# Routed expert scatter-adds: completion tracking split over two semaphores, with the wait on the neighbouring tile decided by where the expert changes

A Trainium2 kernel in raw Bass, reviewed for correctness before it was run.

## The reference

~~~python
import numpy as np
import jax
import jax.numpy as jnp
def _softmax(x, axis=-1):
    return jax.nn.softmax(x, axis=axis)
def _gelu(x):
    return jax.nn.gelu(x, approximate=True)
def _silu(x):
    return jax.nn.silu(x)
def _sigmoid(x):
    return jax.nn.sigmoid(x)
def _layernorm(x, axis=-1, eps=1e-05):
    m = jnp.mean(x, axis=axis, keepdims=True)
    v = jnp.var(x, axis=axis, keepdims=True)
    return (x - m) / jnp.sqrt(v + eps)
def _scatter_add(tgt, idx, src, axis=0):
    return tgt.at[idx].add(src)
def _segment_sum(src, seg, n):
    return jax.ops.segment_sum(src, seg, n)
kernel_name = 'mk_xattn_ffn_d1_seqx_r4_ad2f57'
def setup_inputs(seed: int=0):
    np.random.seed(seed)
    _w = jnp.asarray
    def _rec_inputs():
        import jax
        import jax.numpy as jnp
        _rk = jax.random.key(seed)
        x = 7.22e-05 + 1 * jax.random.normal(jax.random.fold_in(_rk, 1), (4, 512, 512), jnp.float32)
        _lenS = 512 - jax.random.randint(jax.random.fold_in(_rk, 7), (4,), 0, max(1, 512 // 4) + 1, jnp.int32)
        _lenS2 = 512 - jax.random.randint(jax.random.fold_in(_rk, 8), (4,), 0, max(1, 512 // 4) + 1, jnp.int32)
        _ctx_2048P = jax.random.normal(jax.random.fold_in(_rk, 11), (4, 16, 512), jnp.float32)
        _ctx_2048c = jax.random.dirichlet(jax.random.fold_in(_rk, 511), 0.3 * jnp.ones((16,), jnp.float32), (4, 512))
        _ctx_2048t = jnp.einsum('bsk,bkd->bsd', _ctx_2048c, _ctx_2048P)
        _ctx_2048t = _ctx_2048t * jax.lax.rsqrt(jnp.mean(jnp.square(_ctx_2048t)) + 1e-12) * 0.953939
        ctx_2048 = -0.000514642 + 1.00011 * (_ctx_2048t + 0.3 * jax.random.normal(jax.random.fold_in(_rk, 611), (4, 512, 512), jnp.float32))
        return (x, ctx_2048)
    x, ctx_2048 = _rec_inputs()
    def _L0_xattn_setup():
        import jax, jax.numpy as jnp
        import numpy as np
        D_MODEL = 512
        NUM_HEADS = 16
        HEAD_DIM = D_MODEL // NUM_HEADS
        def _fq_sym(x, axis):
            s = jnp.max(jnp.abs(x), axis=axis, keepdims=True) / 127.0
            s = jnp.maximum(s, 1e-08)
            q = jnp.clip(jnp.round(x / s), -127.0, 127.0) * s
            return x + jax.lax.stop_gradient(q - x)
        def _fq_unsigned(x, axis):
            s = jnp.max(x, axis=axis, keepdims=True) / 255.0
            s = jnp.maximum(s, 1e-08)
            q = jnp.clip(jnp.round(x / s), 0.0, 255.0) * s
            return x + jax.lax.stop_gradient(q - x)
        key = jax.random.key(seed)
        ks = jax.random.split(key, 8)
        B, N, M, C = (2, 512, 128, D_MODEL)
        return {'x': jax.random.normal(ks[0], (B, N, C), jnp.float32), 'cond': jax.random.normal(ks[1], (B, M, C), jnp.float32), 'Wq': jax.random.normal(ks[2], (C, C), jnp.float32) * 0.02, 'bq': jnp.zeros((C,), jnp.float32), 'Wkv': jax.random.normal(ks[3], (C, 2 * C), jnp.float32) * 0.02, 'bkv': jnp.zeros((2 * C,), jnp.float32), 'Wp': jax.random.normal(ks[4], (C, C), jnp.float32) * 0.02, 'bp': jnp.zeros((C,), jnp.float32)}
    _L0_xattn_all = _L0_xattn_setup()
    _L0_xattn_in = {k: v for k, v in _L0_xattn_all.items() if k in ('Wq', 'bq', 'Wkv', 'bkv', 'Wp', 'bp')}
    del _L0_xattn_all
    def _L0_ffn_setup():
        import jax, jax.numpy as jnp
        import numpy as np
        B, S, D = (2, 512, 512)
        I = 256
        E = 32
        K = 4
        NS = 1
        ALPHA = 7.0
        def _clamped_swiglu(x, wg, wu, wd):
            g = jnp.clip(x @ wg.T, -ALPHA, ALPHA)
            u = jnp.clip(x @ wu.T, -ALPHA, ALPHA)
            return jax.nn.silu(g) * u @ wd.T
        key = jax.random.key(seed)
        ks = jax.random.split(key, 9)
        s = 0.02
        return {'hidden': jax.random.normal(ks[0], (B, S, D), jnp.float32), 'router_w': jax.random.normal(ks[1], (E, D), jnp.float32) * s, 'expert_bias': jax.random.normal(ks[2], (E,), jnp.float32) * s, 'gate_w': jax.random.normal(ks[3], (E, I, D), jnp.float32) * s, 'up_w': jax.random.normal(ks[4], (E, I, D), jnp.float32) * s, 'down_w': jax.random.normal(ks[5], (E, D, I), jnp.float32) * s, 'shared_gate_w': jax.random.normal(ks[6], (NS * I, D), jnp.float32) * s, 'shared_up_w': jax.random.normal(ks[7], (NS * I, D), jnp.float32) * s, 'shared_down_w': jax.random.normal(ks[8], (D, NS * I), jnp.float32) * s}
    _L0_ffn_all = _L0_ffn_setup()
    _L0_ffn_in = {k: v for k, v in _L0_ffn_all.items() if k in ('router_w', 'expert_bias', 'gate_w', 'up_w', 'down_w', 'shared_gate_w', 'shared_up_w', 'shared_down_w')}
    del _L0_ffn_all
    return {'x': x, 'ctx_2048': ctx_2048, 'L0_xattn_Wq': _L0_xattn_in['Wq'], 'L0_xattn_bq': _L0_xattn_in['bq'], 'L0_xattn_Wkv': _L0_xattn_in['Wkv'], 'L0_xattn_bkv': _L0_xattn_in['bkv'], 'L0_xattn_Wp': _L0_xattn_in['Wp'], 'L0_xattn_bp': _L0_xattn_in['bp'], 'L0_ffn_router_w': _L0_ffn_in['router_w'], 'L0_ffn_expert_bias': _L0_ffn_in['expert_bias'], 'L0_ffn_gate_w': _L0_ffn_in['gate_w'], 'L0_ffn_up_w': _L0_ffn_in['up_w'], 'L0_ffn_down_w': _L0_ffn_in['down_w'], 'L0_ffn_shared_gate_w': _L0_ffn_in['shared_gate_w'], 'L0_ffn_shared_up_w': _L0_ffn_in['shared_up_w'], 'L0_ffn_shared_down_w': _L0_ffn_in['shared_down_w']}
def reference(x, ctx_2048, L0_xattn_Wq, L0_xattn_bq, L0_xattn_Wkv, L0_xattn_bkv, L0_xattn_Wp, L0_xattn_bp, L0_ffn_router_w, L0_ffn_expert_bias, L0_ffn_gate_w, L0_ffn_up_w, L0_ffn_down_w, L0_ffn_shared_gate_w, L0_ffn_shared_up_w, L0_ffn_shared_down_w):
    import jax
    import jax.numpy as jnp
    def _L0_xattn_ref(x, cond, Wq, bq, Wkv, bkv, Wp, bp):
        import jax, jax.numpy as jnp
        import numpy as np
        D_MODEL = 512
        NUM_HEADS = 16
        HEAD_DIM = D_MODEL // NUM_HEADS
        def _fq_sym(x, axis):
            s = jnp.max(jnp.abs(x), axis=axis, keepdims=True) / 127.0
            s = jnp.maximum(s, 1e-08)
            q = jnp.clip(jnp.round(x / s), -127.0, 127.0) * s
            return x + jax.lax.stop_gradient(q - x)
        def _fq_unsigned(x, axis):
            s = jnp.max(x, axis=axis, keepdims=True) / 255.0
            s = jnp.maximum(s, 1e-08)
            q = jnp.clip(jnp.round(x / s), 0.0, 255.0) * s
            return x + jax.lax.stop_gradient(q - x)
        B, N, C = x.shape
        H, hd = (NUM_HEADS, HEAD_DIM)
        q = (x @ Wq + bq).reshape(1, B * N, H, hd)
        kv = (cond @ Wkv + bkv).reshape(1, -1, 2, H, hd)
        k, v = (kv[:, :, 0], kv[:, :, 1])
        scale = 1.0 / np.sqrt(hd).astype(np.float32)
        q = jnp.transpose(q * scale, (0, 2, 1, 3))
        k = jnp.transpose(k, (0, 2, 1, 3))
        v = jnp.transpose(v, (0, 2, 1, 3))
        q = _fq_sym(q, axis=-1)
        k = _fq_sym(k, axis=-1)
        v = _fq_sym(v, axis=2)
        attn = jnp.einsum('bhqd,bhkd->bhqk', q, k)
        attn = jax.nn.softmax(attn.astype(jnp.float32), axis=-1)
        attn = _fq_unsigned(attn, axis=-1)
        out = jnp.einsum('bhqk,bhkd->bhqd', attn, v)
        out = jnp.transpose(out, (0, 2, 1, 3)).reshape(B, N, C)
        return out @ Wp + bp
    def _L0_ffn_ref(hidden, router_w, expert_bias, gate_w, up_w, down_w, shared_gate_w, shared_up_w, shared_down_w):
        import jax, jax.numpy as jnp
        import numpy as np
        B, S, D = (2, 512, 512)
        I = 256
        E = 32
        K = 4
        NS = 1
        ALPHA = 7.0
        def _clamped_swiglu(x, wg, wu, wd):
            g = jnp.clip(x @ wg.T, -ALPHA, ALPHA)
            u = jnp.clip(x @ wu.T, -ALPHA, ALPHA)
            return jax.nn.silu(g) * u @ wd.T
        Bb, Ss, Dd = hidden.shape
        flat = hidden.reshape(-1, Dd)
        T = flat.shape[0]
        logits = flat @ router_w.T
        scores = jnp.sqrt(jax.nn.softplus(logits))
        _, idx = jax.lax.top_k(scores + expert_bias, K)
        topv = jnp.take_along_axis(scores, idx, axis=1)
        topv = topv / (topv.sum(axis=-1, keepdims=True) + 1e-20)
        probs = jnp.zeros((T, E), flat.dtype).at[jnp.arange(T)[:, None], idx].set(topv)
        def body(acc, xs):
            wg, wu, wd, p = xs
            return (acc + p[:, None] * _clamped_swiglu(flat, wg, wu, wd), None)
        out, _ = jax.lax.scan(body, jnp.zeros_like(flat), (gate_w, up_w, down_w, probs.T))
        out = out + _clamped_swiglu(flat, shared_gate_w, shared_up_w, shared_down_w)
        return out.reshape(Bb, Ss, Dd)
    x = x + _L0_xattn_ref(_layernorm(x, axis=-1), ctx_2048, L0_xattn_Wq, L0_xattn_bq, L0_xattn_Wkv, L0_xattn_bkv, L0_xattn_Wp, L0_xattn_bp)
    x = x + _L0_ffn_ref(_layernorm(x, axis=-1), L0_ffn_router_w, L0_ffn_expert_bias, L0_ffn_gate_w, L0_ffn_up_w, L0_ffn_down_w, L0_ffn_shared_gate_w, L0_ffn_shared_up_w, L0_ffn_shared_down_w)
    return x
_drawn_inputs = setup_inputs
def setup_inputs(seed=0):
    import zlib
    import numpy as np
    out = dict(_drawn_inputs(seed))
    spreads = {'L0_xattn_bq': (0.0, 0.8), 'L0_xattn_bkv': (0.0, 0.1), 'L0_xattn_bp': (0.0, 0.1)}
    factors = {'L0_xattn_Wq': 8.0,
     'L0_ffn_router_w': 3.509,
     'L0_ffn_expert_bias': 8.0,
     'L0_ffn_gate_w': 3.322,
     'L0_ffn_up_w': 3.257,
     'L0_ffn_down_w': 3.252}
    for name, (base, spread) in spreads.items():
        noise = np.random.default_rng([zlib.crc32(name.encode()), seed]).standard_normal(out[name].shape)
        drawn = base * np.exp(spread * noise) if base else spread * noise
        out[name] = jnp.asarray(drawn.astype(out[name].dtype))
    for name, factor in factors.items():
        out[name] = (out[name] * factor).astype(out[name].dtype)
    return out
~~~

## The kernel before

This version passed the check below.

Parts that the change does not touch are left out, as marked.

~~~python
import math
from contextlib import ExitStack
import concourse.bass as bass
from concourse import mybir
F32 = mybir.dt.float32
BF16 = mybir.dt.bfloat16
F16 = mybir.dt.float16
I32 = mybir.dt.int32
U32 = mybir.dt.uint32
I8 = mybir.dt.int8
U8 = mybir.dt.uint8
U16 = mybir.dt.uint16
ACT = mybir.ActivationFunctionType
ALU = mybir.AluOpType
AX = mybir.AxisListType
P = 128
ROUND = 1.5 * 2.0 ** 23
def attention_and_experts(nc, x, ctx_in, wq, wkv, wp, biases, bv, router, ebias, moe_w, out):
    T, D = x.shape
    TK = ctx_in.shape[0]
    DC = D // P
    HD = 32
    H = D // HD
    TT = T // P
    KT = TK // P
    GK = KT // DC
    E = router.shape[1] // DC
    I = D // 2
    TOP = 4
    EW = moe_w.shape[2]
    HALF = TK // 2
    LAG = 7
    BEHIND = 3
    OUT_AT = (9, 10, 11, 13, 14)
    NS = 4
    SURE = T * TOP // P
    RT = SURE + E
    NT = RT + 8
    RING = 8
    FREE_RING = 5
    SHARED = TT
    LIST_AT = (9, 10, 11, 12)
    AHEAD = 2
    SHARED_PIECES = 4
    SHARED_AT = (5, 6, 7, 8)
    QSCALE = 1.0 / math.sqrt(HD)
    LN255 = math.log(255.0)
    EPS = 1e-5
    PAIR = 2 * H
    xn2_dram = nc.dram_tensor("xn2_dram", (T, D + E), F32, kind="Internal").ap()
    xn_dram = nc.dram_tensor("xn_dram", (T, D), F32, kind="Internal").ap()
    with ExitStack() as es:
        def sb(name, shape, dt):
            return es.enter_context(nc.sbuf_tensor(name, shape, dt))
        psS = [es.enter_context(nc.psum_tensor(f"psS{c}", [P, HALF], F32)) for c in range(2)]
        psAV = [es.enter_context(nc.psum_tensor(f"psAV{c}", [P, D], F32)) for c in range(2)]
        psT = es.enter_context(nc.psum_tensor("psT", [P, D], F32))
        psP = es.enter_context(nc.psum_tensor("psP", [P, D], F32))
# ... lines 59 to 73 left out
        WORDS = 50900
# ... lines 75 to 105 left out
        Z = [cut(H) for _ in range(2)]
        x1_stats = cut(8)
        x1_sum, x1_squares, minus_mean = x1_stats[:, 0:1], x1_stats[:, 1:2], x1_stats[:, 2:3]
        M = cut(2 * NS)
        NB = cut(NS)
# ... lines 111 to 131 left out
        S = [cut(TK) for _ in range(NS)]
# ... lines 133 to 142 left out
        MU = 4
# ... lines 144 to 149 left out
        hT = [cut(I).rearrange("p (c t) -> p c t", c=I // P) for _ in range(2)]
        y_all = cut(MU * D)
        y = [y_all[:, l * D:(l + 1) * D] for l in range(MU)]
        assert at[0] <= 12 * TK // 2
        absl, ex, u, lnu, inv, score, sel, full, prod, share = (
            cut(TT * E).rearrange("p (t e) -> p t e", t=TT) for _ in range(10))
        onehot = [cut(TT * E).rearrange("p (t e) -> p t e", t=TT) for _ in range(TOP)]
        maskb = cut(TT * E // 2, BF16)
        top8 = cut(TT * 8).rearrange("p (t k) -> p t k", t=TT)
        top8i = cut(TT * 8, U32).rearrange("p (t k) -> p t k", t=TT)
        topf = cut(TT * TOP).rearrange("p (t k) -> p t k", t=TT)
        slotf, slot_n = (cut(TOP * TT).rearrange("p (k t) -> p k t", k=TOP) for _ in range(2))
        slot_i = cut(TOP * TT // 2, F16).rearrange("p (k t) -> p k t", k=TOP)
        share_sum = cut(TT)
        tiles_of, ends, base, ones_e = cut(E), cut(E), cut(E), cut(E)
        ends_i = cut(E, I32)
        extraf = cut(1)
        extra_sb = cut(1, I32)
        ends_col = cut(1)
        passed_hot = cut(NT // 2, BF16)
        te_sb = cut(NT, I32)
        pad_of, token_id = cut(NT), cut(TT)
        rows_sb = cut(NT, I32)
        tile_rows = [cut(1, I32) for _ in range(MU)]
        next_rows = [cut(1, I32) for _ in range(MU)]
        kept_all = cut(MU)
        kept = [kept_all[:, l:l + 1] for l in range(MU)]
        share_last = cut(1)
        turned_at = shared_w
        blocks = [turned_at[:, i * D:(i + 1) * D].rearrange("p (c t b) -> p c t b", c=DC, t=4) for i in range(2)]
        xT_routed = [turned_at[:, (2 + i) * D:(3 + i) * D].rearrange("p (c t) -> p c t", c=DC) for i in range(MU)]
        assert (2 + MU) * D <= EW
        assert at[0] <= (H * TK + KT * D) // 2
        ring = cut(RING * EW)
        lists = ring[:, FREE_RING * EW:RING * EW]
        place_words, named_words = TT * P // 2, TT * NT // 2
        place_hot = [lists[:, i * place_words:(i + 1) * place_words].bitcast(F16).rearrange("p (t i) -> p t i", t=TT)
                     for i in range(2)]
        lists = lists[:, 2 * place_words:]
        named = [lists[:, i * named_words:(i + 1) * named_words].bitcast(F16).rearrange("p (t n) -> p t n", t=TT)
# ... lines 190 to 193 left out
        def bank_of(k):
            return psAV[0][:] if isinstance(k, int) and k <= AHEAD else bankT
        bankH = psP[:, 0:I]
        bankG = (psS[0][:, 0:D], psS[0][:, D:2 * D])
        bankY = (psS[1][:, 0:D], psS[1][:, D:2 * D])
        bankR = psAV[0][:]
        bankX = psAV[1][:]
        bankL = psAV[0][:, 0:NT]
        def sem(name):
            return es.enter_context(nc.semaphore(name))
# ... lines 204 to 216 left out
        constants_ready = sem("constants_ready")
        down_mm = sem("down_mm")
        exp_done = sem("exp_done")
        gu_mm = sem("gu_mm")
# ... lines 221 to 234 left out
        logits_cp = sem("logits_cp")
        passed = sem("passed")
        probs_ready = sem("probs_ready")
        q8_ready = sem("q8_ready")
# ... lines 239 to 287 left out
        xn_in = sem("xn_in")
        y_ready = sem("y_ready")
        s_top = sem("r_top")
        r_totals = sem("r_totals")
# ... lines 292 to 296 left out
        share_stored = sem("share_stored")
        share_kept = sem("share_kept")
        last_kept = sem("last_kept")
        te_ready = sem("te_ready")
        rows_ready = sem("rows_ready")
        tile_rows_ready = sem("tile_rows_ready")
        next_rows_ready = sem("next_rows_ready")
        shared_in = sem("shared_in")
        expert_there = sem("expert_there")
        context_in = [sem(f"context_in_{i}") for i in range(4)]
        half_max = [sem(f"half_max_{i}") for i in range(2)]
        keys_moved = [sem(f"keys_moved_{i}") for i in range(2)]
        ln_ag = sem("ln_ag")
        ln_bn = sem("ln_bn")
        mean_ready = sem("mean_ready")
        x1_squared = sem("x1_squared")
        ln_root = [sem(f"ln_root_{i}") for i in range(2)]
        expert_in = [sem(f"expert_in_{i}") for i in range(RING)]
        added = sem("added")
        own_in = [sem(f"own_in_{i}") for i in range(MU)]
        probs_moved = [sem(f"probs_moved_{i}") for i in range(NS)]
        queries_moved = [sem(f"queries_moved_{i}") for i in range(2)]
        minus_ready = sem("minus_ready")
        scores_made = [sem(f"scores_made_{i}") for i in range(2)]
        tokens_in = [sem(f"tokens_in_{i}") for i in range(4)]
        y_stored = [sem(f"y_stored_{i}") for i in range(2)]
        def due(value):
            return not isinstance(value, int) or value > 0
        def apart(eng, value):
            if not isinstance(value, int):
                eng.sem_inc(passed, 1)
        def there(t):
            return not isinstance(t, int) or 0 <= t < TT
        def within(n):
            return not isinstance(n, int) or 0 <= n < TT * H
        block = es.enter_context(nc.Block())
        def bc(ap, n):
            return ap.unsqueeze(2).to_broadcast([P, ap.shape[1], n])
        def hv(ap):
            return ap.rearrange("p (h d) -> p h d", h=H)
        def query_bank(t):
            return psS[1][:, D:2 * D] if isinstance(t, int) and t == 0 else psP[:]
        def pe_query(pe, t, stage):
            if not there(t):
                return
            if stage == 0:
                pe.wait_ge(xn_in, 16 * (t + 1))
# ... lines 344 to 364 left out
        def pe_finish(pe, t, stage, bank):
            if not there(t):
                return
            if stage == 0:
                pe.wait_ge(attn_done, t + 1)
                pe.wait_ge(query_ev, t + 3 if not isinstance(t, int) else min(t + 3, TT))
                for c in range(DC):
                    last = nc.tensor.transpose(psT[:, c * P:(c + 1) * P], an[:, c * P:(c + 1) * P], ident[:])
# ... lines 373 to 384 left out
        def pe_route(pe, t, stage):
            if not there(t):
                return
            if stage == 0:
                pe.wait_ge(xn2_ready, t + 1)
                pe.wait_ge(attn_ev, t + 2 if not isinstance(t, int) else min(t + 2, TT))
                for c in range(DC):
                    last = nc.tensor.transpose(psT[:, c * P:(c + 1) * P], xn2[:, c * P:(c + 1) * P], ident[:])
                last.then_inc(router_tr, 1)
            else:
                pe.wait_ge(router_ev, t + 1)
                pe.wait_ge(q8_ready, t + 4 if not isinstance(t, int) else min(t + 4, TT))
                for c in range(DC):
                    last = nc.tensor.matmul(psP[:, 0:E], xn2T[:, c, :], router_sb[:, c, :],
# ... lines 399 to 505 left out
        def dve_scale(dve, t):
            if not there(t):
                return
            dve.wait_ge(query_mm, t + 1)
            nc.vector.tensor_reduce(amax, hv(query_bank(t)), AX.X, ALU.max, apply_absolute_value=True).then_inc(q_amax, 1)
        def dve_whole(dve, t, p):
            if not there(t):
# ... lines 513 to 572 left out
        def pool_scale(pool, t, p):
            pool.wait_ge(q_amax, t + 1)
            apart(pool, t + 1)
            nc.gpsimd.tensor_scalar(sq[p], amax, QSCALE / 127.0, 1e-8, ALU.mult, ALU.max).then_inc(q_scale, 1)
            pool.wait_ge(q_scale, t + 1)
            apart(pool, t + 1)
# ... lines 579 to 706 left out
        def pool_constants(pool):
# ... lines 708 to 714 left out
            pool.wait_ge(r_iota, 5)
            nc.gpsimd.tensor_copy(count[:], count_i[:]).then_inc(r_iota, 1)
            nc.gpsimd.tensor_copy(part[:], part_i[:]).then_inc(r_iota, 1)
            pool.wait_ge(r_iota, 7)
            nc.gpsimd.tensor_copy(count_h[:], count[:]).then_inc(r_iota, 1)
        def pe_tokens(pe, k, l):
            pe.wait_ge(own_in[l], 16 * (k // MU + 1))
# ... lines 722 to 730 left out
        def pe_hidden(pe, k, o):
# ... lines 732 to 741 left out
            last.then_inc(h_tr, 1)
        def pe_up(pe, k, o, w, seen=None, xo=None):
            pe.wait_ge(xT_ready, (k if seen is None else seen) + 1)
            if due(k - 1):
                pe.wait_ge(gu_ready, k - 1)
# ... lines 747 to 749 left out
        def pe_down(pe, k, o, w):
            pe.wait_ge(hT_ready, k + 1)
            if due(k - 1):
                pe.wait_ge(y_ready, k - 1)
            for c in range(I // P):
                last = nc.tensor.matmul(bankY[o], hT[o][:, c, :], w(DC * 2 * I + c * D, D),
                                        start=(c == 0), stop=(c == I // P - 1))
            last.then_inc(down_mm, 1)
        def act_tokens(act, k, o):
            act.wait_ge(tokens_tr, k + 1)
# ... lines 760 to 762 left out
        def act_hidden(act, k, o):
            act.wait_ge(h_tr, k + 1)
            if due(k - 1):
                act.wait_ge(down_mm, k - 1)
            nc.scalar.activation(hT[o].rearrange("p c t -> p (c t)"), bankH, ACT.Copy).then_inc(hT_ready, 1)
        def act_silu(act, k, o):
# ... lines 769 to 772 left out
        def dve_gate(dve, k, o):
            dve.wait_ge(gu_mm, k + 1)
            if due(k - 1):
                dve.wait_ge(silu_ready, k - 1)
            nc.vector.tensor_scalar(gu[o], bankG[o], 7.0, -7.0, ALU.min, ALU.max).then_inc(gu_ready, 1)
        def dve_hid(dve, k, o):
            dve.wait_ge(silu_ready, k + 1)
# ... lines 780 to 831 left out
        def pe_ends(pe):
            pe.wait_ge(r_ends, 1)
            nc.tensor.transpose(bankX[0:E, E:E + P], ends, ident[:]).then_inc(r_totals, 1)
        def pe_experts(pe):
            pe.wait_ge(r_ends, 2)
# ... lines 837 to 844 left out
        def act_early_out(act, k):
            o = k % 2
            act.wait_ge(down_mm, k + 1)
            if k >= 2:
                act.wait_ge(y_stored[o], 16 * (k // 2))
            nc.scalar.activation(y[o], bankY[o], ACT.Copy).then_inc(y_ready, 1)
        def act_early(act):
            for l in range(PAIR):
# ... lines 853 to 883 left out
        def dve_early(dve):
# ... lines 885 to 890 left out
            v_ = nc.vector
            def gate(k):
                dve_gate(dve, k, k % 2)
            def hidden(k):
# ... lines 895 to 911 left out
            dve.wait_ge(r_exp, 1)
            v_.tensor_scalar(u, ex, 1.0, None, ALU.add).then_inc(r_plus, 1)
            dve.wait_ge(r_plus, 1)
            then(v_.tensor_scalar(full, u, -1.0, None, ALU.add))
# ... lines 916 to 927 left out
            for t in range(TT):
                v_.max(top8[:, t, :], sel[:, t, :]).then_inc(s_top, 1)
            hidden(2)
            dve.wait_ge(s_top, TT)
# ... lines 932 to 941 left out
            then(v_.tensor_tensor(onehot[2], grid, topf[:, :, 2:3].to_broadcast([P, TT, E]), ALU.is_equal))
            gate(4)
            then(v_.tensor_tensor(full, full, onehot[2], ALU.add))
            then(v_.tensor_tensor(onehot[3], grid, topf[:, :, 3:4].to_broadcast([P, TT, E]), ALU.is_equal))
# ... lines 946 to 948 left out
            then(v_.tensor_tensor(prod, score, full, ALU.mult))
            gate(5)
            then(v_.tensor_reduce(share_sum, prod, AX.X, ALU.add))
            hidden(5)
            then(v_.tensor_scalar(share_sum, share_sum, 1e-20, None, ALU.add))
            then(v_.reciprocal(share_sum, share_sum))
            v_.tensor_tensor(share, prod, share_sum.unsqueeze(2).to_broadcast([P, TT, E]), ALU.mult).then_inc(share_ready, 1)
            then(v_.memset(ones_e, 1.0))
            dve.wait_ge(r_totals, 1)
            then(v_.tensor_scalar(tiles_of, bankX[:, 0:E], 1.0 / P, (P - 1.0) / P - 0.5 + 0.5 / P, ALU.mult, ALU.add))
            then(v_.tensor_scalar(tiles_of, tiles_of, ROUND, ROUND, ALU.add, ALU.subtract))
            v_.tensor_tensor_scan(ends, ones_e, tiles_of, 0.0, ALU.mult, ALU.add).then_inc(r_ends, 1)
            dve.wait_ge(r_ends, 1)
            then(v_.tensor_tensor(base, ends, tiles_of, ALU.subtract))
            then(v_.tensor_scalar(base, base, float(P), None, ALU.mult))
            gate(6)
            then(v_.tensor_tensor(sel, bankR.rearrange("p (t e) -> p t e", t=TT),
                                  base.unsqueeze(1).to_broadcast([P, TT, E]), ALU.add))
# ... lines 967 to 971 left out
            then(v_.tensor_tensor(prod, onehot[2], sel, ALU.mult))
            gate(7)
            then(v_.tensor_reduce(slotf[:, 2, :], prod, AX.X, ALU.add))
            hidden(7)
# ... lines 976 to 981 left out
            def name_of(j, half):
                if j >= 2:
                    dve.wait_ge(listed, j - 1)
                for t in range(half * TT // 2, (half + 1) * TT // 2):
                    last = v_.tensor_scalar(named[j % 2][:, t, :], count[:, 0:NT], slot_n[:, j, t:t + 1],
                                            token_id[:, t:t + 1], ALU.is_equal, ALU.mult)
                last.then_inc(list_made, 1)
# ... lines 989 to 995 left out
            for j in range(TOP):
                gate(8 + j)
                hidden(8 + j)
                name_of(j, 0)
                name_of(j, 1)
                place_of(j)
                if j == 0:
                    dve.wait_ge(r_totals, 2)
                    then(v_.tensor_copy(ends_col[0:E, :], bankX[0:E, E:E + 1]))
                    v_.tensor_scalar(passed_hot[0:E, :], count[0:E, 0:NT], ends_col[0:E, :], None, ALU.is_ge).then_inc(r_ends, 1)
            gate(12)
            hidden(12)
            dve.wait_ge(listed, TOP)
            then(v_.tensor_scalar(pad_of, bankL, 0.0, 2.0 * T, ALU.is_equal, ALU.mult))
            v_.scalar_tensor_tensor(rows_sb, bankL, -1.0, pad_of, ALU.add, ALU.add).then_inc(rows_ready, 1)
            then(v_.tensor_scalar(extraf, ends[:, E - 1:E], 0.5, -SURE / 2.0 + 0.25, ALU.mult, ALU.add))
            then(v_.tensor_scalar(extraf, extraf, ROUND, ROUND, ALU.add, ALU.subtract))
            then(v_.tensor_scalar(extraf, extraf, 0.0, None, ALU.max))
            v_.tensor_copy(extra_sb, extraf).then_inc(r_extra, 1)
            v_.tensor_copy(ends_i, ends).then_inc(r_extra, 1)
            gate(13)
            hidden(13)
            dve.wait_ge(r_totals, 3)
            v_.tensor_scalar(te_sb, bankX[:, E + P:E + P + NT], E - 1.0, None, ALU.min).then_inc(te_ready, 1)
            gate(14)
            hidden(14)
            gate(15)
            hidden(15)
        def load_expert(sp, e, s, piece):
            words = slice(piece * EW // 2, (piece + 1) * EW // 2)
            sp.dma_start(ring[:, s * EW + words.start:s * EW + words.stop], moe_w[e, :, words]).then_inc(expert_in[s], 16)
        def sp_early(sp):
            def tokens(k):
                sp.dma_start(xg[k % MU][:, 0:D], rows(xn2_dram, k)[:, 0:D]).then_inc(own_in[k % MU], 16)
            for l in range(PAIR):
                sp_step(sp, TT // 2, l)
                if l == 5:
                    for k in range(AHEAD):
                        sp.wait_ge(tokens_tr, k + 1)
                        tokens(k + MU)
            sp.wait_ge(x1_stored, 16 * TT)
            sp.wait_ge(xn2_stored, 16 * TT)
# ... lines 1038 to 1050 left out
            for s in range(FREE_RING):
                sp.wait_ge(expert_in[s], 32)
                sp.sem_inc(expert_there, 1)
            sp.wait_ge(listed, TOP)
            for s in range(FREE_RING, RING):
                for piece in range(2):
                    load_expert(sp, s, s, piece)
        def sp_experts(sp):
            for s in range(FREE_RING, RING):
                sp.wait_ge(expert_in[s], 32)
                sp.sem_inc(expert_there, 1)
            sp.wait_ge(r_extra, 2)
            for e in range(RING, E):
                s = e % RING
                done = sp.value_load(ends_i[0:1, e - RING:e - RING + 1], min_val=0, max_val=RT) + SHARED
                sp.wait_ge(down_mm, done)
                apart(sp, done)
                load_expert(sp, e, s, 0)
                if e > RING:
                    sp.wait_ge(expert_in[(e - 1) % RING], 32 * ((e - 1) // RING + 1))
                    sp.sem_inc(expert_there, 1)
                sp.wait_ge(down_mm, done + 1)
                apart(sp, done)
                load_expert(sp, e, s, 1)
            sp.wait_ge(expert_in[(E - 1) % RING], 32 * ((E - 1) // RING + 1))
            sp.sem_inc(expert_there, 1)
        def sp_end(sp):
            extra = sp.value_load(extra_sb[0:1, 0:1], min_val=0, max_val=E // 2)
            end = extra * 2 + (SHARED + SURE)
            sp.wait_ge(added, 16 * (extra * 2 + SURE))
            apart(sp, end)
        FIRST = SHARED // MU
        BY_PE = MU - 1
        GROUPS = SURE // MU
        def column(ap, k):
            return ap[:, k:k + 1] if isinstance(k, int) else ap[:, bass.ds(k, 1)]
        def later(kk, l):
            return not isinstance(kk, int) or MU * kk + l > SHARED
        def routed(eng, step, tail):
            eng.wait_ge(r_extra, 2)
            extra = eng.value_load(extra_sb[0:1, 0:1], min_val=0, max_val=E // 2)
            for l in range(MU):
                step(eng, FIRST, l)
            with eng.Fori(FIRST + 1, FIRST + GROUPS) as kk:
                for l in range(MU):
                    step(eng, kk, l)
            with eng.Fori(FIRST + GROUPS, FIRST + GROUPS + E // MU) as kk:
                for half in range(2):
                    with eng.If(2 * kk + half < extra + 2 * (FIRST + GROUPS)):
                        for l in (2 * half, 2 * half + 1):
                            step(eng, kk, l)
            tail(eng, extra * 2 + (SHARED + SURE))
        def pool_gather(pool, l, list_column):
            nc.gpsimd.indirect_dma_start(out=xg[l], out_offset=None, in_=xn2_dram,
                                         in_offset=bass.IndirectOffsetOnAxis(list_column, 0),
                                         bounds_check=T - 1, oob_is_err=False).then_inc(tokens_in[l], 16)
        def pool_add(pool, out_rows, values, landed):
            nc.gpsimd.indirect_dma_start(out=out, out_offset=bass.IndirectOffsetOnAxis(out_rows, 0),
                                         in_=values, in_offset=None, compute_op=ALU.add,
                                         bounds_check=T - 1, oob_is_err=False).then_inc(landed, 16)
        def pool_gather_next(pool, kk, l):
            k = MU * kk + l
            pool.wait_ge(share_kept, k - SHARED + 1)
            apart(pool, k)
            if isinstance(kk, int):
                if k - SHARED < BY_PE:
                    pool.wait_ge(tokens_tr, k + 1)
                pool_gather(pool, l, rows_sb[:, k - SHARED + MU:k - SHARED + MU + 1])
            else:
                pool.wait_ge(next_rows_ready, k - SHARED - 2 * MU + 2)
                apart(pool, k)
                pool_gather(pool, l, next_rows[l])
        def pool_step_routed(pool, kk, l):
            k = MU * kk + l
            if isinstance(kk, int) and l < BY_PE - 1:
                for n in ((0, 1), (2,))[l]:
                    pool_gather_next(pool, kk, n)
            pool_gather_next(pool, kk + (l + BY_PE) // MU, (l + BY_PE) % MU)
            pool.wait_ge(y_ready, k + 1)
            apart(pool, k)
            if later(kk, l):
                pool.wait_ge(added, 16 * (k - SHARED))
                apart(pool, k)
            pool.wait_ge(tile_rows_ready, k - SHARED + 1)
            apart(pool, k)
            pool_add(pool, tile_rows[l], y[l], added)
        def pool_tail(pool, end):
            pool.wait_ge(added, 16 * (end - SHARED))
            apart(pool, end)
            for l in range(MU):
                pool.wait_ge(tokens_in[l], 16 * ((end - SHARED + MU + BY_PE + MU - 1 - l) // MU))
                apart(pool, end)
        def pool_early(pool):
            def add(k):
                pool.wait_ge(y_ready, k + 1)
                pool.wait_ge(x1_stored, 16 * (k + 1))
                pool_add(pool, own_rows[:, k:k + 1], y[k % 2], y_stored[k % 2])
            for l in range(PAIR):
                pool_step(pool, TT // 2, l)
                if l == 3:
                    add(0)
            for k in range(1, SHARED):
                add(k)
                if k == SHARED - 4:
                    pool_first(pool)
        def pool_first(pool):
            pool.wait_ge(rows_ready, 1)
# ... lines 1158 to 1165 left out
        def expert_of(eng, k):
            return eng.value_load(column(te_sb[0:1, :], k - SHARED), min_val=0, max_val=E - 1)
        def weights_of(e):
            return lambda at0, n: ring[:, bass.ds((e % RING) * EW + at0, n)]
        def pe_gathered(pe, kk, l):
            pe.wait_ge(tokens_in[l], 16 * (kk - FIRST + 1))
            pe.wait_ge(xT_ready, MU * kk + l)
            for c in range(DC):
# ... lines 1174 to 1184 left out
        def pe_routed(pe, kk, l):
            k, o, b = MU * kk + l, l % 2, (l - 1) % 2
            by_pe = isinstance(kk, int) and l < BY_PE
            if not later(kk, l):
                pe.wait_ge(te_ready, 1)
            e = expert_of(pe, k)
            if later(kk, l):
                w_before = weights_of(expert_of(pe, k - 1))
            else:
# ... lines 1194 to 1196 left out
            pe.wait_ge(expert_there, e + 1)
            pe_up_around(pe, k, weights_of(e), xT[o] if by_pe else xT_routed[l], (later(kk, l), o))
            if later(kk, l):
                pe_down(pe, k - 1, b, w_before)
        def pe_end(pe, end):
            last_weights = weights_of(expert_of(pe, end - 1))
            pe_hidden(pe, end - 1, 1)
            pe_down(pe, end - 1, 1, last_weights)
        def act_place(act, kk, l, pieces):
            k, i = MU * kk + l, l % 2
            whole = xT_routed[l].rearrange("p c (t b) -> p c t b", t=4)
            for piece in pieces:
                if piece == 0:
                    act.wait_ge(turned, k - SHARED - BY_PE + 1)
                    if isinstance(kk, int) and k - SHARED < BY_PE + MU:
                        act.wait_ge(down_mm, SHARED)
                    else:
                        act.wait_ge(gu_mm, k - MU + 1)
                    nc.scalar.activation(xT_routed[l].rearrange("p c t -> p (c t)"),
                                         blocks[i].rearrange("p c t b -> p (c t b)"), ACT.Copy).then_inc(placed, 1)
                else:
                    g, j = (piece - 1) // 2, (piece - 1) % 2
                    to, of = slice(32 * (2 * g + j), 32 * (2 * g + j + 1)), slice(32 * (2 * g + 1 - j), 32 * (2 * g + 2 - j))
                    if piece == 1:
                        act.wait_ge(placed, 4 * (k - SHARED - BY_PE) + 1)
                    last = piece == 4
                    nc.scalar.activation(whole[to, :, 1 - j::2, :], blocks[i][of, :, j::2, :],
                                         ACT.Copy).then_inc(xT_ready if last else placed, 1)
        def act_routed(act, kk, l):
            k, o, b = MU * kk + l, l % 2, (l - 1) % 2
            n = (kk + (l + 2) // MU, (l + 2) % MU)
            if not later(kk, l):
                act_tokens(act, k, o)
            if isinstance(kk, int) and l + 1 < BY_PE:
                act_tokens(act, k + 1, b)
            if later(kk, l):
                act_hidden(act, k - 1, b)
            if later(kk, l):
                act_place(act, n[0], n[1], (0, 1))
            act_silu(act, k, o)
            if later(kk, l):
                act_place(act, n[0], n[1], (2, 3, 4))
        def act_end(act, end):
            act_hidden(act, end - 1, 1)
        def dve_routed_out(dve, k, l, to=None):
            o = l % 2
            dve.wait_ge(down_mm, k + 1)
            if not isinstance(k, int):
                dve.wait_ge(added, 16 * (k - SHARED - 2))
            elif l < 2:
                dve.wait_ge(y_stored[o], 16 * SHARED // 2)
            gate = kept[l] if to is None else share_last
            nc.vector.tensor_scalar(y[l] if to is None else to, bankY[o], gate, None, ALU.mult).then_inc(y_ready, 1)
        def dve_tile_rows(dve, kk, l):
            k = MU * kk + l
            if not isinstance(k, int):
                dve.wait_ge(added, 16 * (k - SHARED - 3))
            nc.vector.tensor_copy(tile_rows[l], column(rows_sb, k - SHARED)).then_inc(tile_rows_ready, 1)
        def dve_turn(dve, kk, l, h):
            k, i = MU * kk + l, l % 2
            if h == 0:
                dve.wait_ge(tokens_in[l], 16 * (kk - FIRST + 1))
                if isinstance(kk, int) and k - SHARED < BY_PE + 2:
                    dve.wait_ge(down_mm, SHARED)
                else:
                    dve.wait_ge(xT_ready, k - 1)
            rows_in = slice(64 * h, 64 * h + 64)
            for g in range(2):
                last = nc.vector.transpose(
                    blocks[i][64 * g:64 * g + 64, :, 2 * h:2 * h + 2, :].rearrange("p c t b -> p c (t b)"),
                    xg[l][rows_in, 0:D].rearrange("p (c g d) -> p c g d", c=DC, g=2)[:, :, g, :])
            if h == 1:
                last.then_inc(turned, 1)
        def dve_keep(dve, kk, l):
            k = MU * kk + l
            e = expert_of(dve, k)
            dve.wait_ge(tokens_in[l], 16 * (kk - FIRST + 1))
            if not isinstance(kk, int) or kk > FIRST:
                dve.wait_ge(y_ready, k - MU + 1)
            nc.vector.tensor_copy(kept[l], xg[l][:, bass.ds(e + D, 1)]).then_inc(share_kept, 1)
        def dve_next_rows(dve, kk, l):
            k = MU * kk + l
            nc.vector.tensor_copy(next_rows[l], column(rows_sb, k - SHARED + MU)).then_inc(next_rows_ready, 1)
        def dve_routed(dve, kk, l):
            k, o, b = MU * kk + l, l % 2, (l - 1) % 2
            n = (kk + (l + BY_PE) // MU, (l + BY_PE) % MU)
            if not later(kk, l):
                dve.wait_ge(te_ready, 1)
                for first in range(BY_PE):
                    dve_keep(dve, kk, first)
            dve_gate(dve, k, o)
            dve_turn(dve, n[0], n[1], 0)
            dve_hid(dve, k, o)
            if later(kk, l):
                dve.wait_ge(share_kept, k - SHARED)
                dve_routed_out(dve, k - 1, (l - 1) % MU)
            dve_turn(dve, n[0], n[1], 1)
            dve_keep(dve, n[0], n[1])
            if not isinstance(kk, int):
                dve_next_rows(dve, n[0], n[1])
            dve_tile_rows(dve, kk, l)
        def dve_end(dve, end):
            dve.wait_ge(share_kept, end - SHARED)
            last = (end - 1) % MU
            nc.vector.tensor_copy(share_last, kept_all[:, bass.ds(last, 1)]).then_inc(last_kept, 1)
            dve.wait_ge(last_kept, 1)
            dve_routed_out(dve, end - 1, 1, y_all[:, bass.ds(last * D, D)])
        @block.sync
        def _(sp):
            sp.dma_start(bias_sb, biases).then_inc(bias_in, 16)
            sp.dma_start(ct[0], rows(ctx_in, 0)).then_inc(context_in[0], 16)
            wkv_chunks = wkv.rearrange("(c p) n -> p c n", p=P)
            for r in range(1, 4):
                sp.dma_start(ct[r], rows(ctx_in, r)).then_inc(context_in[r], 16)
            sp.dma_start(wkv_sb[:, :, D:2 * D], wkv_chunks[:, :, D:2 * D]).then_inc(w_kv, 16)
            sp.dma_start(bvT, bv).then_inc(w_kv, 16)
            sp.dma_start(x_buf[0], rows(x, 0)).then_inc(x_in, 16)
            sp.dma_start(wkv_sb[:, :, 0:D], wkv_chunks[:, :, 0:D]).then_inc(w_k, 16)
            def load_context(g, r):
                i = 4 * g + r
                sp.wait_ge(c_tr, i + 1)
                apart(sp, i + 1)
                nxt = ctx_in[bass.ds((i + 4) * P, P), :] if not isinstance(i, int) else rows(ctx_in, i + 4)
                sp.dma_start(ct[r], nxt).then_inc(context_in[r], 16)
            def move_biases(j, moved):
# ... lines 1322 to 1350 left out
            def move_keys(g, r):
                i = 4 * g + r
                sp.wait_ge(k_low, i + 1)
                apart(sp, i + 1)
                dst = kT[:, :, bass.ds(i * P, P)] if not isinstance(i, int) else kT[:, :, i * P:(i + 1) * P]
                sp.dma_start_transpose(dst, kst[r % 2].rearrange("p h j d -> p (h j d)")).then_inc(keys_moved[r % 2], 16)
            def keys(g, prefetch):
# ... lines 1358 to 1479 left out
        def _(dve):
# ... lines 1481 to 1489 left out
            def keys(g):
# ... lines 1491 to 1501 left out
                if not last:
                    dve.wait_ge(v_amax, 4 * g + DC)
                    if not first:
                        nc.vector.tensor_tensor(svm, svm, vmax, ALU.max).then_inc(v_top, 1)
                        dve.wait_ge(v_top, g)
                for r in range(4):
                    i = 4 * g + r
                    ps = bankK[r]
                    dve.wait_ge(k_mm, i + 1)
                    nc.vector.tensor_reduce(kamax, hv(ps), AX.X, ALU.max, apply_absolute_value=True).then_inc(k_amax, 1)
                    dve.wait_ge(k_amax, i + 1)
                    nc.vector.tensor_scalar(ksc, kamax, 1.0 / 127.0, 1e-8, ALU.mult, ALU.max).then_inc(k_scale, 1)
                    dve.wait_ge(k_scale, i + 1)
                    nc.vector.reciprocal(krc, ksc).then_inc(k_recip, 1)
# ... lines 1516 to 1525 left out
            def values(m):
                col = slice(m, m + 1)
                dve.wait_ge(v_amax, KT + m - DC + 1)
                nc.vector.tensor_tensor(svm[:, col], svm[:, col], vmax[:, col], ALU.max).then_inc(v_top, 1)
                dve.wait_ge(v_top, GK - 2 + m + 1)
                nc.vector.tensor_scalar(sv[:, col], svm[:, col], 1.0 / 127.0, 1e-8, ALU.mult, ALU.max).then_inc(v_scale, 1)
                dve.wait_ge(v_scale, m + 1)
                nc.vector.reciprocal(rv[:, col], sv[:, col]).then_inc(v_recip, 1)
# ... lines 1534 to 1616 left out
def kernel(**inputs):
# ... lines 1618 to 1622 left out
    D = x.shape[-1]
    def expert(gate, up, down):
        return np.concatenate([_chunks(np.concatenate([gate.T, up.T], axis=1)), _chunks(down.T)], axis=1)
    routed = [expert(*w) for w in zip(a["L0_ffn_gate_w"], a["L0_ffn_up_w"], a["L0_ffn_down_w"])]
# ... lines 1627 to 1642 left out
    for name, array in arrays.items():
        array = np.ascontiguousarray(array)
        fed[f"in_{name}"] = array
        aps[name] = nc.dram_tensor(f"in_{name}", array.shape, mybir.dt.from_np(array.dtype), kind="ExternalInput").ap()
    out = nc.dram_tensor("out_y", (x.size // D, D), F32, kind="ExternalOutput").ap()
# ... lines 1648 to 1651 left out
~~~

## The change

Until now each routed tile's accumulating scatter into `out` waited for every earlier one to land. Tiles of one expert never share a token, so two neighbouring adds may be in flight together unless the expert changes between them. The change gives even and odd tiles their own `added` semaphore and has the Vector engine build a table, `after_changes`, of the count to wait for at each change of expert. The Pool engine loads that count per tile; the waits that guard `y`, `tile_rows` and the end of the kernel are rewritten for the two semaphores.

~~~diff
--- before.py
+++ after.py
@@ -167,8 +167,10 @@
         extra_sb = cut(1, I32)
         ends_col = cut(1)
         passed_hot = cut(NT // 2, BF16)
         te_sb = cut(NT, I32)
+        changes = cut(NT)
+        after_changes = cut(NT, I32)
         pad_of, token_id = cut(NT), cut(TT)
         rows_sb = cut(NT, I32)
         tile_rows = [cut(1, I32) for _ in range(MU)]
         next_rows = [cut(1, I32) for _ in range(MU)]
@@ -311,9 +313,9 @@
         mean_ready = sem("mean_ready")
         x1_squared = sem("x1_squared")
         ln_root = [sem(f"ln_root_{i}") for i in range(2)]
         expert_in = [sem(f"expert_in_{i}") for i in range(RING)]
-        added = sem("added")
+        added = [sem(f"added_{i}") for i in range(2)]
         own_in = [sem(f"own_in_{i}") for i in range(MU)]
         probs_moved = [sem(f"probs_moved_{i}") for i in range(NS)]
         queries_moved = [sem(f"queries_moved_{i}") for i in range(2)]
         minus_ready = sem("minus_ready")
@@ -1015,9 +1017,13 @@
             v_.tensor_copy(ends_i, ends).then_inc(r_extra, 1)
             gate(13)
             hidden(13)
             dve.wait_ge(r_totals, 3)
-            v_.tensor_scalar(te_sb, bankX[:, E + P:E + P + NT], E - 1.0, None, ALU.min).then_inc(te_ready, 1)
+            then(v_.tensor_scalar(te_sb, bankX[:, E + P:E + P + NT], E - 1.0, None, ALU.min))
+            then(v_.memset(changes[:, 0:1], 0.0))
+            then(v_.tensor_tensor(changes[:, 1:NT], te_sb[:, 1:NT], te_sb[:, 0:NT - 1], ALU.not_equal))
+            then(v_.scalar_tensor_tensor(changes, count[:, 0:NT], 8.0, changes, ALU.mult, ALU.mult))
+            v_.tensor_scalar(after_changes, changes, 1.0, None, ALU.max).then_inc(te_ready, 1)
             gate(14)
             hidden(14)
             gate(15)
             hidden(15)
@@ -1076,10 +1082,11 @@
             sp.sem_inc(expert_there, 1)
         def sp_end(sp):
             extra = sp.value_load(extra_sb[0:1, 0:1], min_val=0, max_val=E // 2)
             end = extra * 2 + (SHARED + SURE)
-            sp.wait_ge(added, 16 * (extra * 2 + SURE))
-            apart(sp, end)
+            for j in range(2):
+                sp.wait_ge(added[j], 16 * extra + 8 * SURE)
+                apart(sp, end)
         FIRST = SHARED // MU
         BY_PE = MU - 1
         GROUPS = SURE // MU
         def column(ap, k):
@@ -1119,25 +1126,35 @@
             else:
                 pool.wait_ge(next_rows_ready, k - SHARED - 2 * MU + 2)
                 apart(pool, k)
                 pool_gather(pool, l, next_rows[l])
+        def turns(kk, l):
+            return 2 * (kk - FIRST) + l // 2
         def pool_step_routed(pool, kk, l):
             k = MU * kk + l
+            if not later(kk, l):
+                pool.wait_ge(te_ready, 1)
+            changed = pool.value_load(column(after_changes[0:1, :], k - SHARED), min_val=0, max_val=8 * NT)
             if isinstance(kk, int) and l < BY_PE - 1:
                 for n in ((0, 1), (2,))[l]:
                     pool_gather_next(pool, kk, n)
             pool_gather_next(pool, kk + (l + BY_PE) // MU, (l + BY_PE) % MU)
             pool.wait_ge(y_ready, k + 1)
             apart(pool, k)
-            if later(kk, l):
-                pool.wait_ge(added, 16 * (k - SHARED))
-                apart(pool, k)
+            own = l % 2
             pool.wait_ge(tile_rows_ready, k - SHARED + 1)
             apart(pool, k)
-            pool_add(pool, tile_rows[l], y[l], added)
+            if due(turns(kk, l)):
+                pool.wait_ge(added[own], 16 * turns(kk, l))
+                apart(pool, k)
+            if later(kk, l):
+                pool.wait_ge(added[1 - own], changed + 8 * own)
+                pool.sem_inc(passed, 1)
+            pool_add(pool, tile_rows[l], y[l], added[own])
         def pool_tail(pool, end):
-            pool.wait_ge(added, 16 * (end - SHARED))
-            apart(pool, end)
+            for j in range(2):
+                pool.wait_ge(added[j], 8 * (end - SHARED))
+                apart(pool, end)
             for l in range(MU):
                 pool.wait_ge(tokens_in[l], 16 * ((end - SHARED + MU + BY_PE + MU - 1 - l) // MU))
                 apart(pool, end)
         def pool_early(pool):
@@ -1237,21 +1254,20 @@
             if later(kk, l):
                 act_place(act, n[0], n[1], (2, 3, 4))
         def act_end(act, end):
             act_hidden(act, end - 1, 1)
-        def dve_routed_out(dve, k, l, to=None):
-            o = l % 2
+        def dve_routed_out(dve, kk, l):
+            k, o = MU * kk + l, l % 2
             dve.wait_ge(down_mm, k + 1)
-            if not isinstance(k, int):
-                dve.wait_ge(added, 16 * (k - SHARED - 2))
+            if not isinstance(kk, int):
+                dve.wait_ge(added[o], 16 * (turns(kk, l) - 1) + (l == MU - 1))
             elif l < 2:
                 dve.wait_ge(y_stored[o], 16 * SHARED // 2)
-            gate = kept[l] if to is None else share_last
-            nc.vector.tensor_scalar(y[l] if to is None else to, bankY[o], gate, None, ALU.mult).then_inc(y_ready, 1)
+            nc.vector.tensor_scalar(y[l], bankY[o], kept[l], None, ALU.mult).then_inc(y_ready, 1)
         def dve_tile_rows(dve, kk, l):
             k = MU * kk + l
             if not isinstance(k, int):
-                dve.wait_ge(added, 16 * (k - SHARED - 3))
+                dve.wait_ge(added[l % 2], 16 * (turns(kk, l) - 1))
             nc.vector.tensor_copy(tile_rows[l], column(rows_sb, k - SHARED)).then_inc(tile_rows_ready, 1)
         def dve_turn(dve, kk, l, h):
             k, i = MU * kk + l, l % 2
             if h == 0:
@@ -1288,9 +1304,9 @@
             dve_turn(dve, n[0], n[1], 0)
             dve_hid(dve, k, o)
             if later(kk, l):
                 dve.wait_ge(share_kept, k - SHARED)
-                dve_routed_out(dve, k - 1, (l - 1) % MU)
+                dve_routed_out(dve, kk + (l + MU - 1) // MU - 1, (l - 1) % MU)
             dve_turn(dve, n[0], n[1], 1)
             dve_keep(dve, n[0], n[1])
             if not isinstance(kk, int):
                 dve_next_rows(dve, n[0], n[1])
@@ -1299,9 +1315,12 @@
             dve.wait_ge(share_kept, end - SHARED)
             last = (end - 1) % MU
             nc.vector.tensor_copy(share_last, kept_all[:, bass.ds(last, 1)]).then_inc(last_kept, 1)
             dve.wait_ge(last_kept, 1)
-            dve_routed_out(dve, end - 1, 1, y_all[:, bass.ds(last * D, D)])
+            dve.wait_ge(down_mm, end)
+            dve.wait_ge(added[1], 8 * (end - SHARED) - 32)
+            nc.vector.tensor_scalar(y_all[:, bass.ds(last * D, D)], bankY[1], share_last, None,
+                                    ALU.mult).then_inc(y_ready, 1)
         @block.sync
         def _(sp):
             sp.dma_start(bias_sb, biases).then_inc(bias_in, 16)
             sp.dma_start(ct[0], rows(ctx_in, 0)).then_inc(context_in[0], 16)
~~~

## The check

The check is the build for the chip, then a run in the instruction-level simulator with its race detector on. The run must end, and the outputs must be finite and agree with the reference within bounds. The ways it can end:

A. it passes
B. a data race: two accesses to the same memory (SBUF, PSUM or DRAM) that nothing orders, a PSUM bank conflict among them
C. a semaphore race: a wait that different increments can meet, or an increment or clear that is not ordered with a wait and can change what the wait sees
D. deadlock or hang: instructions wait on each other for ever, whether the build finds the cycle, the simulator stops, or the run times out
E. NaN or inf turns up in an output or on the way
F. wrong values: finite, but they differ from the reference by more than the check allows
G. a read of memory that was never written or still holds another tile's data, or an access out of bounds
H. the build refuses the kernel: no space, an operand or instruction that the hardware rules do not allow, or a check of the builder such as low-precision accumulation
I. the chip stops the program with an error

## The review, before the run

Sizes: T = 2048, SHARED = 16, SURE = 64, NT = 104, MU = 4. Let p = k − SHARED.

**Overlapping adds on `out` (highest risk).** An accumulating DMA holds nothing between its read and its write, so two adds in flight must touch different rows.
- Before add p, Pool waits `added[own], 16 * turns(kk, l)`. `turns` is 2(kk − FIRST) + l//2, exactly the own-parity adds before p, so p−2 and older have landed.
- p−3 landed before p−1 was issued, by the same line one step earlier. Only p−1 can be in flight.
- If the expert changes at p, the loaded value is 8p and the wait is 8p + 8·own. Even p has p/2 odd predecessors, giving 8p. Odd p has (p+1)/2 even ones, giving 8p + 8. Both are the full count.
- If it does not change, p−1 and p belong to one expert. Top-4 names a token at most once per expert, so their rows are disjoint. Pad rows are 2T−1 and fall to `bounds_check=T - 1`.

Could the race detector treat each indirect add as touching all of `out`? The earlier version already leaves `add(1)` and `add(2)` of `pool_early` unordered. `act_early_out` for k = 2 waits only on `y_stored[0]`, and it passed. Whole-tensor tracking would have flagged that.

**Table.**
- `count` starts at 0, since `passed_hot` compares it with `ends_col` to give the expert of tile n.
- Column 0 is set by memset and columns 1..103 by `not_equal`. Each step is closed by `then`, and `te_ready` rises on the last one.
- Pool waits `te_ready` before its first `value_load`. PE and DVE still see `te_sb` ordered through the same increment.
- The largest column is 95 (k = 111), so a loaded value is at most 760, under `8 * NT`. All values are exact in fp32.

**Odd wait values.** An unchanged tile waits for 1 or 9, and `dve_routed_out` adds 1 for l = 3. These avoid a wait on zero. Adds on one semaphore are serialized by the own-parity wait, so only one DMA can cross each threshold. No data relies on a partial count: for l = 3 the needed part is 16·(turns − 1), and the +1 only asks for more.

**Reuse of `y[l]`.** The last reader is add p−4, and turns − 1 own-parity adds run through p−4. For p = 4 the wait is `added[0]` ≥ 16. For p = 3, reached with kk − 1 = FIRST, it is ≥ 1, though `y[3]` is fresh. In `dve_end`, 8·(end − SHARED) − 32 is 16·(n/2 − 2) for n = end − SHARED, again through p−4.

**Reuse of `tile_rows[l]`.** It has the same bound; p = 6 waits for 32, so adds 0 and 2 have landed.

**Deadlock.** The strictest new wait is DVE writing `y[3]` of tile p, in step p+1, which needs some of add p−2. That Pool step needs `keep(p+1)` and `tile_rows` from DVE step p−2, `y_ready` from step p−1, and perhaps add p−3. All are earlier, so there is no cycle.

**End counts.** Each parity makes 32 + extra adds. `sp_end` waits 16·extra + 512 and `pool_tail` 8·(64 + 2·extra), the same number.

**Shared to routed hand-over.** Tile 0 is ordered as before. Tile 1 and later inherit `y_stored[1]` through DVE.

**Hazards the old serial order might have covered.** `xg` and `next_rows` are ordered by `share_kept` and `tokens_in`, not by `added`.

**Space.** 208 more words move `ring`. The assertion `at[0] <= (H * TK + KT * D) // 2` allows 20480. The buffers from `absl` to `share_last` now take about 8.7k words. The visible and implied expert buffers before them look near 11k, so it should fit, but those lines are not all shown.

**Build.** The `value_load` and register-wait forms are already used on Pool. One extra semaphore is negligible.

Least trust: the unordered add pair within one expert, `pool.wait_ge(added[1 - own], changed + 8 * own)`, because it depends on rows being tracked exactly, pads included.

A 78%, B 9%, C 4%, D 2%, E 0.5%, F 2%, G 1%, H 3%, I 0.5%

Forecast: A.

## The result

The version failed with a semaphore race.

~~~text
SemaphoreRace: Pool (I-2697) waits for semaphore $224 added_0 >= 9, which can be met part-way through Pool (I-2673) (incremented it to 16): on hardware the wait may pass before all of it has landed.
~~~

## The repair

A later version passed the same check. Against the failing version:

~~~diff
--- before.py
+++ after.py
@@ -1015,20 +1015,19 @@
             then(v_.tensor_scalar(extraf, extraf, 0.0, None, ALU.max))
             v_.tensor_copy(extra_sb, extraf).then_inc(r_extra, 1)
             v_.tensor_copy(ends_i, ends).then_inc(r_extra, 1)
             gate(13)
             hidden(13)
             dve.wait_ge(r_totals, 3)
             then(v_.tensor_scalar(te_sb, bankX[:, E + P:E + P + NT], E - 1.0, None, ALU.min))
             then(v_.memset(changes[:, 0:1], 0.0))
             then(v_.tensor_tensor(changes[:, 1:NT], te_sb[:, 1:NT], te_sb[:, 0:NT - 1], ALU.not_equal))
-            then(v_.scalar_tensor_tensor(changes, count[:, 0:NT], 8.0, changes, ALU.mult, ALU.mult))
-            v_.tensor_scalar(after_changes, changes, 1.0, None, ALU.max).then_inc(te_ready, 1)
+            v_.tensor_scalar(after_changes, changes, 16.0, None, ALU.mult).then_inc(te_ready, 1)
             gate(14)
             hidden(14)
             gate(15)
             hidden(15)
         def load_expert(sp, e, s, piece):
             words = slice(piece * EW // 2, (piece + 1) * EW // 2)
             sp.dma_start(ring[:, s * EW + words.start:s * EW + words.stop], moe_w[e, :, words]).then_inc(expert_in[s], 16)
         def sp_early(sp):
             def tokens(k):
@@ -1127,33 +1126,35 @@
                 pool.wait_ge(next_rows_ready, k - SHARED - 2 * MU + 2)
                 apart(pool, k)
                 pool_gather(pool, l, next_rows[l])
         def turns(kk, l):
             return 2 * (kk - FIRST) + l // 2
         def pool_step_routed(pool, kk, l):
             k = MU * kk + l
             if not later(kk, l):
                 pool.wait_ge(te_ready, 1)
-            changed = pool.value_load(column(after_changes[0:1, :], k - SHARED), min_val=0, max_val=8 * NT)
+            changed = pool.value_load(column(after_changes[0:1, :], k - SHARED), min_val=0, max_val=16)
             if isinstance(kk, int) and l < BY_PE - 1:
                 for n in ((0, 1), (2,))[l]:
                     pool_gather_next(pool, kk, n)
             pool_gather_next(pool, kk + (l + BY_PE) // MU, (l + BY_PE) % MU)
             pool.wait_ge(y_ready, k + 1)
             apart(pool, k)
             own = l % 2
             pool.wait_ge(tile_rows_ready, k - SHARED + 1)
             apart(pool, k)
             if due(turns(kk, l)):
                 pool.wait_ge(added[own], 16 * turns(kk, l))
                 apart(pool, k)
-            if later(kk, l):
-                pool.wait_ge(added[1 - own], changed + 8 * own)
+            if isinstance(kk, int) and l in (1, 2):
+                pool.wait_ge(added[1 - own], 16)
+            elif later(kk, l):
+                pool.wait_ge(added[1 - own], changed + 16 * (turns(kk, l) + own - 1))
                 pool.sem_inc(passed, 1)
             pool_add(pool, tile_rows[l], y[l], added[own])
         def pool_tail(pool, end):
             for j in range(2):
                 pool.wait_ge(added[j], 8 * (end - SHARED))
                 apart(pool, end)
             for l in range(MU):
                 pool.wait_ge(tokens_in[l], 16 * ((end - SHARED + MU + BY_PE + MU - 1 - l) // MU))
                 apart(pool, end)
@@ -1253,19 +1254,19 @@
             act_silu(act, k, o)
             if later(kk, l):
                 act_place(act, n[0], n[1], (2, 3, 4))
         def act_end(act, end):
             act_hidden(act, end - 1, 1)
         def dve_routed_out(dve, kk, l):
             k, o = MU * kk + l, l % 2
             dve.wait_ge(down_mm, k + 1)
             if not isinstance(kk, int):
-                dve.wait_ge(added[o], 16 * (turns(kk, l) - 1) + (l == MU - 1))
+                dve.wait_ge(added[o], 16 * (turns(kk, l) - (l != MU - 1)))
             elif l < 2:
                 dve.wait_ge(y_stored[o], 16 * SHARED // 2)
             nc.vector.tensor_scalar(y[l], bankY[o], kept[l], None, ALU.mult).then_inc(y_ready, 1)
         def dve_tile_rows(dve, kk, l):
             k = MU * kk + l
             if not isinstance(k, int):
                 dve.wait_ge(added[l % 2], 16 * (turns(kk, l) - 1))
             nc.vector.tensor_copy(tile_rows[l], column(rows_sb, k - SHARED)).then_inc(tile_rows_ready, 1)
         def dve_turn(dve, kk, l, h):
~~~

## Which parts matter

Each of these was run through the same check:

- the repair without its part at lines 1136 to 1136 (from `changed = pool.value_load(column(after_changes[0:1, :], k - SHARED), m`) of the failing version: passed the check
- only the part of the repair at lines 1149 to 1150 (from `if later(kk, l):`) of the failing version: failed with a semaphore race ("SemaphoreRace: DVE (I-6159) waits for semaphore $225 added_1 >= 1, which can be met part-way through Pool (I-2697) (incremented it to 16): on hardware the wait may pass before all of it has landed.")
- the repair without its part at lines 1262 to 1262 (from `dve.wait_ge(added[o], 16 * (turns(kk, l) - 1) + (l == MU - 1))`) of the failing version: failed with a semaphore race ("SemaphoreRace: DVE (I-6157) waits for semaphore $225 added_1 >= 1, which can be met part-way through Pool (I-2697) (incremented it to 16): on hardware the wait may pass before all of it has landed.")
- only the part of the repair at lines 1024 to 1025 (from `then(v_.scalar_tensor_tensor(changes, count[:, 0:NT], 8.0, changes, AL`) of the failing version: failed with a semaphore race, as before
- only the part of the repair at lines 1136 to 1136 (from `changed = pool.value_load(column(after_changes[0:1, :], k - SHARED), m`) of the failing version: failed with a semaphore race, as before
- only the part of the repair at lines 1262 to 1262 (from `dve.wait_ge(added[o], 16 * (turns(kk, l) - 1) + (l == MU - 1))`) of the failing version: failed with a semaphore race, as before

## Why

The fault is two families of waits whose value is not a whole number of DMA completions.

**Pool.** The table ends in `v_.tensor_scalar(after_changes, changes, 1.0, None, ALU.max)`, so a tile whose expert does not change loads 1. It then waits at `pool.wait_ge(added[1 - own], changed + 8 * own)`, which is 1 for an even tile and 9 for an odd one. Each scatter raises its semaphore by 16.

Let p = k − SHARED.
- The message says I-2673 took `added_0` to 16, so it is the first add there, p = 0.
- A wait of 9 on `added_0` means odd p with no change of expert: 1 + 8.
- It must be p = 1. There `turns` is 0, `due` drops the own-parity wait, and nothing earlier has waited on `added_0`.
- At p = 2 the line `pool.wait_ge(added[own], 16 * turns(kk, l))` waits `added_0` ≥ 16. From then on a wait of 9 is already met.

So p = 1 may pass with 9 of the 16 increments of p = 0 in. That is the report. If p = 2 is also unchanged it waits `added_1` ≥ 1, part-way through p = 1. From p = 3 on, the own-parity waits have covered both thresholds. A tile with a change waits 8p + 8·own, always a multiple of 16.

**DVE.** `16 * (turns(kk, l) - 1) + (l == MU - 1)` adds 1 for l = 3. In the first trip of the first `Fori`, step l = 0 calls `dve_routed_out` with kk − 1 = FIRST and l = 3. There `turns` is 1 and the wait is `added_1` ≥ 1, part-way through the first odd add. Partial runs of the repair report exactly this. On the next trip it would be 33, after earlier DVE waits of at most 32, so again part-way (arithmetic, not run).

**The repair.**
- The part at 1149 to 1150 gives p = 1 and p = 2 a plain wait of 16. Later tiles wait for `changed + 16 * (turns(kk, l) + own - 1)`. Alone, it removes the Pool report and the DVE one appears.
- The part at 1262 makes the l = 3 wait 16·turns. Without it the check fails on DVE; alone it leaves the race in place. So this part is needed. The repair without 1149 to 1150 was not run; by arithmetic the new table with the old wait would ask for 8 at an unchanged p = 1, still part-way.
- The part at 1024 to 1025 makes the table 0 or 16, to match the new sum. Alone it does not help. The whole repair without it was not run. By arithmetic it belongs with the new wait: the old table would give p = 3, if changed, 24 + 16 = 40 on `added_0`, where only 32 can precede it.
- The part at 1136 only narrows `max_val`. The repair passes without it.

Every wait on `added` now asks for whole completions, so the partial waits are really gone. The data ordering was not short before, though. An unchanged p = 1 needs nothing from p = 0, and the l = 3 write needs only 16·(turns − 1). The repair waits longer than the data needs at an unchanged p = 1 or p = 2 and for `y[3]`. It still lets an unchanged neighbouring pair overlap from p = 3 on, and passes.

The evidence does not settle why a floor of 1 was used rather than 0, nor whether a wait of 0 would have been accepted.

## On a chip

By the code shown only the checker objects: the waits that can pass part-way guard no data, because one expert's tiles name different rows and the reuse of `y[3]` is covered by the whole-16 part of its wait. The Trainium skill's page "DMA: Bandwidth & Descriptors" says an intermediate semaphore value does not tell which bytes have landed, so the same form could do harm where data did depend on it; no chip run is shown.

## The review in hindsight

The review found the very values: "An unchanged tile waits for 1 or 9, and `dve_routed_out` adds 1 for l = 3." It then closed the matter with "only one DMA can cross each threshold. No data relies on a partial count", and gave C 4%.

The assumption left unchecked was that a partial wait is acceptable when nothing needs it. Letter C, as worded, concerns what increments can meet a wait, not whether data suffers. A wait of 9 against a step of 16 can be met by a DMA still in flight, whatever follows it.

The code showed it before any run. Every other visible wait on a DMA semaphore is a multiple of 16, and at p = 0 both `due(turns(kk, l))` and `later(kk, l)` are false, so no earlier Pool wait on `added_0` makes the 9 at p = 1 harmless.

The line named as least trusted was one of the two faulty ones, but for another reason: overlap of two adds. That reasoning stood up, since the repaired version keeps the overlap and passes.

## What to carry to other kernels

When a change computes a wait value for a DMA semaphore, list every value the wait can take and check that each is a multiple of 16. A filler such as 1 can be a wait that an unfinished DMA meets, and this check refused one although, by the code shown, no data depended on it. A value that is not a multiple of 16 is already met where the same engine has waited for the full count above it, so look first at the first trips, where no such wait has yet run, and then at values that grow with each trip.
